# A GIN graph layer followed by a top-two mixture-of-experts feed-forward layer

A Trainium2 kernel in raw Bass, and a series of changes to it. Each change is traced through the code, then its result is given.

The kernel splits each batch into two tiles of 512 rows and runs one program per engine, with all order between engines given by counting semaphores. For tile t, with T = 2b + h, `at(t, n, more)` is n·T + more, so each wait names an event by its running count. SP moves data, the tensor engine runs matmuls and transposes into eight PSUM banks, the scalar engine evacuates and activates, the vector engine does LayerNorm, routing, gating and the final sum, and gpsimd adds the diagonal, takes reciprocal roots and broadcasts gates. The expert phase of tile t is interleaved with the graph and routing phases of the next tile. Gates go from `gT` by DMA into `gate_row`, by broadcast into `gate_all`, then into `h2e`, while results leave through `y`; several of these semaphores start one step ahead through an initial `sem_inc`.

## The inputs

The reference program's inputs, by name, type and shape:

~~~text
x: float32 [8, 1024, 128]
adj: float32 [8, 1024, 1024]
L0_gnn_eps: float32 [1]
L0_gnn_W1: float32 [128, 256]
L0_gnn_b1: float32 [256]
L0_gnn_W2: float32 [256, 128]
L0_gnn_b2: float32 [128]
L0_ffn_router_w1: float32 [128, 64]
L0_ffn_router_b1: float32 [64]
L0_ffn_router_w2: float32 [64, 6]
L0_ffn_router_b2: float32 [6]
L0_ffn_expert_w1: float32 [6, 128, 128]
L0_ffn_expert_b1: float32 [6, 128]
L0_ffn_expert_w2: float32 [6, 128, 128]
L0_ffn_expert_b2: float32 [6, 128]
L0_ffn_expert_w3: float32 [6, 128, 128]
L0_ffn_expert_b3: float32 [6, 128]
~~~

## The kernel

This version passes the check below.

~~~python
from contextlib import ExitStack
import concourse.bass as bass
from concourse import mybir
F32 = mybir.dt.float32
F32R = mybir.dt.float32r
ALU = mybir.AluOpType
ACT = mybir.ActivationFunctionType
AX = mybir.AxisListType.X
P = 128
TN = 512
KT = TN // P
LN_EPS = 1e-5
SEL = 32
def build(nc, x, adj, eps, W1, b1, W2, b2, rw1, rb1, rw2, rb2, ew1, eb1, ew2, eb2, ew3, eb3, out):
    B, N, D = x.shape
    HID = W1.shape[1]
    NH = HID // P
    RH = rw1.shape[1]
    E = ew1.shape[0]
    HALVES = N // TN
    TILES = B * HALVES
    Q = 4
    MB = N // (Q * 32)
    RB = TN // 32
    QC = N // Q
    assert D == P and HALVES == 2 and RH <= P and E * 4 <= SEL
    ctx = ExitStack()
    with ctx:
        def sb(name, shape, dt=F32):
            return ctx.enter_context(nc.sbuf_tensor(name, shape, dt))
        def sem(name):
            return ctx.enter_context(nc.semaphore(name))
        ident = sb("ident", [P, P])
        eps_eye = sb("eps_eye", [P, Q, 32])
        eps_col = sb("eps_col", [P, 1])
        half_neg = sb("half_neg", [P, MB])
        first = sb("first", [P, E])
        zero_col = sb("zero_col", [P, 1])
        W1_raw = sb("W1_raw", [P, HID])
        W1_hi, W1_lo = sb("W1_hi", [P, HID], F32R), sb("W1_lo", [P, HID], F32R)
        W2_sb = sb("W2_sb", [P, NH, P])
        bias_rows = sb("bias_rows", [32, P])
        bias_cols = sb("bias_cols", [P, 32])
        cols, i = {}, 0
        for name, n in (("b1", NH), ("b2", 1), ("rb1", 1), ("eb1", E), ("eb2", E), ("eb3", E)):
            cols[name] = bias_cols[:, i:i + n], slice(i, i + n)
            i += n
        assert i <= 32
        b1_col, b2_col, rb1_col, eb1_col, eb2_col, eb3_col = (c for c, _ in cols.values())
        rw1_raw = sb("rw1_raw", [P, P])
        rw1_hi, rw1_lo = sb("rw1_hi", [P, P], F32R), sb("rw1_lo", [P, P], F32R)
        rw2_sb = sb("rw2_sb", [P, E])
        rb2_row = sb("rb2_row", [P, E])
        e1_raw = sb("e1_raw", [P, E, P])
        e1_hi, e1_lo = sb("e1_hi", [P, E, P], F32R), sb("e1_lo", [P, E, P], F32R)
        e2_sb = sb("e2_sb", [P, E, P])
        e3_sb = sb("e3_sb", [P, E, P])
        neg_eb2 = sb("neg_eb2", [P, E])
        cT = sb("cT", [P, E])
        cT_hi = sb("cT_hi", [P, E], F32R)
        cT_stack = sb("cT_stack", [P, P])
        c_stack = sb("c_stack", [P, P], F32R)
        diag_step = QC + 32
        raw = sb("raw", [P, 2, RB * QC + MB * 32])
        adjT = sb("adjT", [P, 2, MB, TN])
        x_perm = sb("x_perm", [P, MB, P])
        xn = sb("xn", [P, MB, P])
        x_nat = sb("x_nat", [P, 2, KT, P])
        bn1 = sb("bn1", [P, MB, 6])
        mv1 = sb("mv1", [P, MB, 2])
        ve1 = sb("ve1", [P, MB])
        rstd1 = sb("rstd1", [P, MB])
        hT_hi, hT_lo = sb("hT_hi", [P, TN], F32R), sb("hT_lo", [P, TN], F32R)
        h1T = sb("h1T", [P, NH, TN])
        goT = sb("goT", [P, TN])
        x2 = sb("x2", [P, 2, KT, P])
        bn2 = sb("bn2", [P, KT, 6])
        mv2 = sb("mv2", [P, KT, 2])
        ve2 = sb("ve2", [P, KT])
        rstd2 = sb("rstd2", [P, KT])
        xn2 = sb("xn2", [P, KT, P])
        xT_hi, xT_lo = sb("xT_hi", [P, 2, TN], F32R), sb("xT_lo", [P, 2, TN], F32R)
        rhT = sb("rhT", [P, TN])
        lg, lgd, ex, pr, pr2 = (sb(n, [P, KT, E]) for n in ("lg", "lgd", "ex", "pr", "pr2"))
        tie, top1, top2, g1, g2 = (sb(n, [P, KT, E]) for n in ("tie", "top1", "top2", "g1", "g2"))
        mx, sm, m1, m2, kk, dm, ed, den, w1, w2 = (
            sb(n, [P, KT]) for n in ("mx", "sm", "m1", "m2", "kk", "dm", "ed", "den", "w1", "w2"))
        gate_hi = sb("gate_hi", [P, KT, E], F32R)
        gates = sb("gates", [P, KT, P])
        gT_stack = sb("gT_stack", [P, TN], F32R)
        gT = sb("gT", [SEL, TN])
        gate_row = sb("gate_row", [1, E, TN])
        gate_all = sb("gate_all", [P, E, TN])
        h1e = sb("h1e", [P, 2, TN])
        h2e = sb("h2e", [P, 2, TN])
        accT = sb("accT", [P, TN])
        y = sb("y", [P, 2, KT, P])
        bank = [ctx.enter_context(nc.psum_tensor(f"bank{i}", [P, TN], F32)) for i in range(8)]
        z1, z2, acc = bank[0:2], bank[2:4], bank[4]
        FA, FB, FC = bank[5:8]
        s_w = sem("weights_in")
        s_apart = sem("waits_passed")
        s_ident = sem("identity")
        s_setup = sem("setup_dve")
        s_setup_pe = sem("setup_pe")
        s_ready = sem("constants_ready")
        s_raw = [sem("adj_in_even"), sem("adj_in_odd")]
        s_xp = sem("x_perm_in")
        s_xnat = [sem("x_nat_in_even"), sem("x_nat_in_odd")]
        s_out = [sem("y_out_even"), sem("y_out_odd")]
        s_diag = sem("diagonal_added")
        s_tp = sem("adj_transposed")
        s_ln1 = sem("ln1_steps")
        s_ve1 = sem("var1_ready")
        s_rstd1 = sem("rstd1_ready")
        s_xn = sem("xn_ready")
        s_agg = sem("agg_done")
        s_hhi = sem("h_hi_ready")
        s_hlo = sem("h_lo_ready")
        s_g1 = sem("gin1_done")
        s_h1 = sem("h1_ready")
        s_g2 = sem("gin2_done")
        s_go = sem("gin_out_ready")
        s_tr = sem("gin_out_in_rows")
        s_ln2 = sem("ln2_steps")
        s_ve2 = sem("var2_ready")
        s_rstd2 = sem("rstd2_ready")
        s_xn2 = sem("xn2_ready")
        s_tr2 = sem("xn2_transposed")
        s_xhi = sem("xT_hi_ready")
        s_xlo = sem("xT_lo_ready")
        s_rt = sem("router1_done")
        s_rh = sem("router_hidden_ready")
        s_lg = sem("logits_done")
        s_rs = sem("routing_steps")
        s_ex = sem("exp_done")
        s_gates = sem("gates_ready")
        s_gt = sem("gates_transposed")
        s_gte = sem("gates_copied")
        s_grow = sem("gate_row_in")
        s_gb = sem("gates_broadcast")
        s_z1 = sem("expert1_done")
        s_h1e = sem("expert_h1_ready")
        s_z2 = sem("expert2_done")
        s_h2e = sem("expert_h2_ready")
        s_l3 = sem("expert3_done")
        s_acc = sem("experts_summed")
        s_acce = sem("acc_copied")
        s_ft = sem("acc_in_rows")
        s_fin = sem("y_ready")
        def after(t, ahead):
            b, h = t
            return b + (h + ahead) // 2, (h + ahead) % 2
        def at(t, per_tile, more=0):
            b, h = t
            return b * (2 * per_tile) + (per_tile * h + more)
        def over_tiles(engine, body):
            with engine.Fori(0, B - 1) as b:
                body((b, 0), True, True)
                body((b, 1), True, True)
            body((B - 1, 0), True, False)
            body((B - 1, 1), False, False)
        def wait_apart(engine, semaphore, value):
            engine.wait_ge(semaphore, value)
            engine.sem_inc(s_apart)
        class Steps:
            def __init__(self, engine, semaphore, base):
                self.engine, self.semaphore, self.base, self.n = engine, semaphore, base, 0
            def then(self, instruction, apart=False):
                instruction.then_inc(self.semaphore, 1)
                self.n += 1
                if apart:
                    wait_apart(self.engine, self.semaphore, self.base + self.n)
                else:
                    self.engine.wait_ge(self.semaphore, self.base + self.n)
        WEIGHT_LOADS = 7 + 8
        block = ctx.enter_context(nc.Block())
        @block.sync
        def _(sp):
            def load_adj(t):
                b, h = t
                src = adj[b, h * TN:(h + 1) * TN, :].rearrange("(k i) (q c) -> q i k c", i=32, q=Q)
                for q in range(Q):
                    dst = raw[32 * q:32 * q + 32, h, 0:RB * QC].rearrange("p (k c) -> p k c", c=QC)
                    sp.dma_start(dst, src[q]).then_inc(s_raw[h], 16)
            def load_x_perm(b):
                src = x[b].rearrange("(q m j) d -> q j m d", q=Q, m=MB)
                for q in range(Q):
                    sp.dma_start(x_perm[32 * q:32 * q + 32, :, :], src[q]).then_inc(s_xp, 16)
            def load_x_nat(t):
                b, h = t
                sp.dma_start(x_nat[:, h], x[b, h * TN:(h + 1) * TN, :].rearrange("(k p) d -> p k d", p=P)) \
                    .then_inc(s_xnat[h], 16)
            for h in range(2):
                sp.sem_inc(s_out[h], 16)
            load_x_perm(0)
            load_adj((0, 0))
            loads = [
                (eps_col[:, :], eps.rearrange("(a n) -> a n", a=1).broadcast_to([P, 1])),
                (W1_raw[:, :], W1),
                (W2_sb[:, :, :], W2.rearrange("(c p) n -> p c n", p=P)),
                (rb2_row[:, :], rb2.rearrange("(a n) -> a n", a=1).broadcast_to([P, E])),
                (e1_raw[:, :, :], ew1.rearrange("e d h -> d e h")),
                (e2_sb[:, :, :], ew2.rearrange("e d h -> d e h")),
                (e3_sb[:, :, :], ew3.rearrange("e d h -> d e h")),
            ]
            for dst, src in loads:
                sp.dma_start(dst, src).then_inc(s_w, 16)
            sp.wait_ge(s_setup, 3)
            sp.dma_start(rw1_raw[:, 0:RH], rw1).then_inc(s_w, 16)
            rows = {name: bias_rows[where, :] for name, (_, where) in cols.items()}
            sp.dma_start(rows["b1"], b1.rearrange("(c p) -> c p", p=P)).then_inc(s_w, 16)
            sp.dma_start(rows["b2"], b2.rearrange("(a p) -> a p", a=1)).then_inc(s_w, 16)
            sp.dma_start(rows["rb1"][:, 0:RH], rb1.rearrange("(a p) -> a p", a=1)).then_inc(s_w, 16)
            for name, rows_in in (("eb1", eb1), ("eb2", eb2), ("eb3", eb3)):
                sp.dma_start(rows[name], rows_in).then_inc(s_w, 16)
            sp.dma_start(rw2_sb[0:RH, :], rw2).then_inc(s_w, 16)
            load_x_nat((0, 0))
            load_adj((0, 1))
            load_x_nat((0, 1))
            def tile(t, front, prep):
                b, h = t
                if prep:
                    wait_apart(sp, s_tp, at(t, MB, MB))
                    load_adj(after(t, 2))
                    if h == 0:
                        wait_apart(sp, s_xn, b + 1)
                        load_x_perm(b + 1)
                    wait_apart(sp, s_xn2, at(t, 1, 1))
                    load_x_nat(after(t, 2))
                wait_apart(sp, s_gte, at(t, 2, 2))
                wait_apart(sp, s_gb, at(t, E, 1))
                sp.dma_start(gate_row[0:1, :, :], gT[3 * E:4 * E, :]).then_inc(s_grow, 16)
                wait_apart(sp, s_fin, at(t, 1, 2))
                sp.dma_start(out[b, h * TN:(h + 1) * TN, :].rearrange("(k p) d -> p k d", p=P), y[:, h]) \
                    .then_inc(s_out[h], 16)
            over_tiles(sp, tile)
            for h in range(2):
                sp.wait_ge(s_out[h], 16 * B + 16)
        @block.gpsimd
        def _(pool):
            nc.gpsimd.memset(ident[:, :], 0.0).then_inc(s_ident, 1)
            nc.gpsimd.memset(half_neg[:, :], -0.5).then_inc(s_ident, 1)
            pool.wait_ge(s_ident, 2)
            nc.gpsimd.affine_select(out=ident[:, :], in_=ident[:, :], compare_op=ALU.not_equal, fill=1.0,
                                    base=0, pattern=[[-1, P]], channel_multiplier=1).then_inc(s_ident, 1)
            def add_diagonal(t):
                b, h = t
                pool.wait_ge(s_raw[h], b * (16 * Q) + 16 * Q)
                for q in range(2 * h, 2 * h + 2):
                    at0 = (q - 2 * h) * MB * QC
                    d = raw[:, h, at0:at0 + MB * diag_step].rearrange("p (m f) -> p m f", f=diag_step)[:, :, 0:32]
                    e = eps_eye[:, q, :].unsqueeze(1).broadcast_to([P, MB, 32])
                    nc.gpsimd.tensor_tensor(d, d, e, ALU.add).then_inc(s_diag, 1)
            def rsqrt1(b):
                pool.wait_ge(s_ve1, b + 1)
                nc.gpsimd.tensor_tensor(rstd1[:, :], ve1[:, :], half_neg[:, :], ALU.pow).then_inc(s_rstd1, 1)
            def rsqrt2(t):
                pool.wait_ge(s_ve2, at(t, 1, 1))
                nc.gpsimd.tensor_tensor(rstd2[:, :], ve2[:, :], half_neg[:, 0:KT], ALU.pow).then_inc(s_rstd2, 1)
            pool.sem_inc(s_gb, 1)
            rsqrt1(0)
            pool.wait_ge(s_ready, 1)
            add_diagonal((0, 0))
            add_diagonal((0, 1))
            rsqrt2((0, 0))
            def tile(t, front, prep):
                b, h = t
                pool.wait_ge(s_grow, at(t, 16, 16))
                wait_apart(pool, s_h2e, at(t, E, 1))
                for e in range(E):
                    nc.gpsimd.partition_broadcast(gate_all[:, e, :], gate_row[0:1, e, :], P).then_inc(s_gb, 1)
                if prep:
                    add_diagonal(after(t, 2))
                if front:
                    rsqrt2(after(t, 1))
                if prep and h == 0:
                    rsqrt1(b + 1)
            over_tiles(pool, tile)
        def ln_stats(dve, steps, bn, mv, ve, src, n):
            for k in range(n):
                last = nc.vector.bn_stats(bn[:, k, :], src[:, k, :])
            steps.then(last, apart=True)
            for k in range(n):
                last = nc.vector.bn_aggr(mv[:, k, :], bn[:, k, :])
            steps.then(last)
            return nc.vector.tensor_scalar(ve[:, :], mv[:, :, 1], LN_EPS, None, ALU.add)
        LN_STEPS = 2
        ROUTE_STEPS, ROUTE_LESS_MAX, ROUTE_LESS_TOP = 25, 3, 14
        @block.vector
        def _(dve):
            def split(dst_hi, dst_lo, src):
                nc.vector.tensor_copy(dst_hi, src).then_inc(s_setup, 1)
                split.n += 1
                dve.wait_ge(s_setup, split.n)
                return nc.vector.tensor_tensor(dst_lo, src, dst_hi.bitcast(F32), ALU.subtract)
            dve.sem_inc(s_h2e, 1)
            dve.sem_inc(s_fin, 1)
            nc.vector.memset(rw1_raw[:, :], 0.0).then_inc(s_setup, 1)
            nc.vector.memset(bias_rows[:, :], 0.0).then_inc(s_setup, 1)
            nc.vector.memset(rw2_sb[:, :], 0.0).then_inc(s_setup, 1)
            nc.vector.memset(gates[:, :, :], 0.0).then_inc(s_setup, 1)
            nc.vector.memset(cT_stack[:, :], 0.0).then_inc(s_setup, 1)
            for e in range(E):
                nc.vector.memset(first[:, e:e + 1], float(E - e)).then_inc(s_setup, 1)
            split.n = 5 + E
            def transpose_adj(t, m0, m1):
                b, h = t
                for m in range(m0, m1):
                    if m == 0:
                        dve.wait_ge(s_diag, at(t, 2, 2))
                        if not (isinstance(b, int) and b == 0):
                            dve.wait_ge(s_agg, at(t, 1, -1))
                    src = raw[:, h, 0:RB * QC].rearrange("p (k m j) -> p m k j", m=MB, j=32)[:, m]
                    nc.vector.transpose(adjT[:, h, m, :].rearrange("p (k i) -> p k i", i=32), src) \
                        .then_inc(s_tp, 1)
            def ln1_stats(b):
                dve.wait_ge(s_xp, b * (16 * Q) + 16 * Q)
                steps = Steps(dve, s_ln1, b * LN_STEPS)
                ln_stats(dve, steps, bn1, mv1, ve1, x_perm, MB).then_inc(s_ve1, 1)
            def ln1_norm(b):
                dve.wait_ge(s_rstd1, b + 1)
                if not (isinstance(b, int) and b == 0):
                    dve.wait_ge(s_agg, b * 2)
                for m in range(MB):
                    last = nc.vector.tensor_scalar(xn[:, m, :], x_perm[:, m, :], mv1[:, m, 0:1],
                                                   rstd1[:, m:m + 1], ALU.subtract, ALU.mult)
                last.then_inc(s_xn, 1)
            def h_lo(t):
                dve.wait_ge(s_hhi, at(t, 1, 1))
                nc.vector.tensor_tensor(hT_lo[:, :], FA[:, :], hT_hi[:, :].bitcast(F32), ALU.subtract) \
                    .then_inc(s_hlo, 1)
            def x_lo(t):
                dve.wait_ge(s_xhi, at(t, 1, 1))
                nc.vector.tensor_tensor(xT_lo[:, t[1], :], FC[:, :], xT_hi[:, t[1], :].bitcast(F32),
                                        ALU.subtract).then_inc(s_xlo, 1)
            def residual_and_stats(t):
                b, h = t
                dve.wait_ge(s_tr, at(t, 1, 1))
                dve.wait_ge(s_xnat[h], b * 16 + 16)
                steps = Steps(dve, s_ln2, at(t, LN_STEPS + 1))
                steps.then(nc.vector.tensor_tensor(x2[:, h].rearrange("p k d -> p (k d)"), FB[:, :],
                                                   x_nat[:, h].rearrange("p k d -> p (k d)"), ALU.add))
                ln_stats(dve, steps, bn2, mv2, ve2, x2[:, h], KT).then_inc(s_ve2, 1)
                assert steps.n == LN_STEPS + 1
            def norm2(t):
                h = t[1]
                dve.wait_ge(s_rstd2, at(t, 1, 1))
                for k in range(KT):
                    last = nc.vector.tensor_scalar(xn2[:, k, :], x2[:, h, k, :], mv2[:, k, 0:1],
                                                   rstd2[:, k:k + 1], ALU.subtract, ALU.mult)
                last.then_inc(s_xn2, 1)
            def expert_gate(t, e):
                dve.wait_ge(s_z2, at(t, E, e + 1))
                dve.wait_ge(s_gb, at(t, E, e + 2))
                if e >= 2:
                    dve.wait_ge(s_l3, at(t, E, e - 1))
                nc.vector.scalar_tensor_tensor(out=h2e[:, e % 2, :], in0=z2[e % 2][:, :],
                                               scalar=neg_eb2[:, e:e + 1], in1=gate_all[:, e, :],
                                               op0=ALU.max, op1=ALU.mult).then_inc(s_h2e, 1)
            def finish(t):
                b, h = t
                dve.wait_ge(s_ft, at(t, 1, 1))
                dve.wait_ge(s_out[h], b * 16 + 16)
                nc.vector.tensor_tensor(y[:, h].rearrange("p k d -> p (k d)"), FB[:, :],
                                        x2[:, h].rearrange("p k d -> p (k d)"), ALU.add).then_inc(s_fin, 1)
            def wide(v):
                return v.unsqueeze(2).broadcast_to([P, KT, E])
            def route(t, between=None):
                TT, v = nc.vector.tensor_tensor, nc.vector
                steps = Steps(dve, s_rs, at(t, ROUTE_STEPS))
                dve.wait_ge(s_lg, at(t, 1, 1))
                firsts = first[:, :].unsqueeze(1).broadcast_to([P, KT, E])
                bias = rb2_row[:, :].unsqueeze(1).broadcast_to([P, KT, E])
                steps.then(TT(lg[:, :, :], FB[:, 0:KT * E].rearrange("p (k e) -> p k e", e=E), bias, ALU.add))
                steps.then(v.reduce_max(mx[:, :], lg[:, :, :], AX))
                steps.then(TT(lgd[:, :, :], lg[:, :, :], wide(mx[:, :]), ALU.subtract))
                if between is not None:
                    between()
                dve.wait_ge(s_ex, at(t, 2, 1))
                steps.then(v.reduce_sum(sm[:, :], ex[:, :, :], AX))
                steps.then(v.reciprocal(den[:, :], sm[:, :]))
                steps.then(TT(pr[:, :, :], ex[:, :, :], wide(den[:, :]), ALU.mult))
                steps.then(v.reduce_max(m1[:, :], pr[:, :, :], AX))
                def pick(dst, probs, top):
                    steps.then(TT(tie[:, :, :], probs, wide(top), ALU.is_equal))
                    steps.then(TT(tie[:, :, :], tie[:, :, :], firsts, ALU.mult))
                    steps.then(v.reduce_max(kk[:, :], tie[:, :, :], AX))
                    return TT(dst, tie[:, :, :], wide(kk[:, :]), ALU.is_equal)
                steps.then(pick(top1[:, :, :], pr[:, :, :], m1[:, :]))
                steps.then(v.scalar_tensor_tensor(out=pr2[:, :, :], in0=top1[:, :, :], scalar=-4.0,
                                                  in1=pr[:, :, :], op0=ALU.mult, op1=ALU.add))
                steps.then(v.reduce_max(m2[:, :], pr2[:, :, :], AX))
                steps.then(TT(dm[:, :], m2[:, :], m1[:, :], ALU.subtract))
                steps.then(pick(top2[:, :, :], pr2[:, :, :], m2[:, :]))
                return steps
            def route_end(t, steps):
                TT, v = nc.vector.tensor_tensor, nc.vector
                dve.wait_ge(s_ex, at(t, 2, 2))
                steps.then(v.tensor_scalar(den[:, :], ed[:, :], 1.0, None, ALU.add))
                steps.then(v.reciprocal(w1[:, :], den[:, :]))
                steps.then(TT(w2[:, :], ed[:, :], w1[:, :], ALU.mult))
                steps.then(TT(g1[:, :, :], top1[:, :, :], wide(w1[:, :]), ALU.mult))
                steps.then(TT(g2[:, :, :], top2[:, :, :], wide(w2[:, :]), ALU.mult))
                steps.then(TT(gates[:, :, 3 * E:4 * E], g1[:, :, :], g2[:, :, :], ALU.add))
                steps.then(v.tensor_copy(gate_hi[:, :, :], gates[:, :, 3 * E:4 * E]))
                v.tensor_copy(gates[:, :, 0:E], gate_hi[:, :, :].bitcast(F32))
                v.tensor_copy(gates[:, :, 2 * E:3 * E], gate_hi[:, :, :].bitcast(F32))
                TT(gates[:, :, E:2 * E], gates[:, :, 3 * E:4 * E], gate_hi[:, :, :].bitcast(F32),
                   ALU.subtract).then_inc(s_gates, 1)
                assert steps.n == ROUTE_STEPS, steps.n
            ln1_stats(0)
            dve.wait_ge(s_w, 16 * WEIGHT_LOADS)
            dve.wait_ge(s_setup, split.n)
            dve.wait_ge(s_ident, 3)
            nc.vector.tensor_scalar(eps_col[:, :], eps_col[:, :], 1.0, None, ALU.add).then_inc(s_setup, 1)
            split.n += 1
            dve.wait_ge(s_setup, split.n)
            nc.vector.tensor_scalar(eps_eye[:, :, :].rearrange("p q j -> p (q j)"), ident[:, :], eps_col[:, 0:1], None, ALU.mult) \
                .then_inc(s_ready, 1)
            ln1_norm(0)
            dve.wait_ge(s_setup_pe, 1)
            nc.vector.tensor_copy(bias_cols[:, :], FC[:, 0:32]).then_inc(s_setup, 1)
            split.n += 1
            dve.wait_ge(s_setup, split.n)
            nc.vector.tensor_scalar(neg_eb2[:, :], eb2_col, -1.0, None, ALU.mult).then_inc(s_ready, 1)
            split(W1_hi[:, :], W1_lo[:, :], W1_raw[:, :])
            split(rw1_hi[:, :], rw1_lo[:, :], rw1_raw[:, :])
            split(e1_hi[:, :, :], e1_lo[:, :, :], e1_raw[:, :, :])
            dve.wait_ge(s_setup_pe, 2)
            nc.vector.tensor_tensor(cT[:, :], FC[:, 0:E], eb3_col, ALU.add).then_inc(s_setup, 1)
            split.n += 1
            dve.wait_ge(s_setup, split.n)
            split(cT_hi[:, :], cT_stack[:, 2 * E:3 * E], cT[:, :])
            nc.vector.tensor_copy(cT_stack[:, 0:E], cT_hi[:, :].bitcast(F32))
            nc.vector.tensor_copy(cT_stack[:, E:2 * E], cT_hi[:, :].bitcast(F32)).then_inc(s_ready, 1)
            dve.wait_ge(s_setup_pe, 3)
            nc.vector.tensor_copy(c_stack[:, :], FC[:, 0:P]).then_inc(s_ready, 1)
            transpose_adj((0, 0), 0, MB)
            h_lo((0, 0))
            transpose_adj((0, 1), 0, MB)
            residual_and_stats((0, 0))
            norm2((0, 0))
            x_lo((0, 0))
            route_end((0, 0), route((0, 0)))
            def tile(t, front, prep):
                b, h = t
                f, p2 = after(t, 1), after(t, 2)
                if front:
                    h_lo(f)
                expert_gate(t, 0)
                if prep:
                    transpose_adj(p2, 0, 2)
                expert_gate(t, 1)
                if prep:
                    transpose_adj(p2, 2, 3)
                expert_gate(t, 2)
                if prep:
                    transpose_adj(p2, 3, 4)
                if front:
                    residual_and_stats(f)
                expert_gate(t, 3)
                if front:
                    norm2(f)
                if prep:
                    transpose_adj(p2, 4, 5)
                expert_gate(t, 4)
                if prep:
                    if h == 0:
                        ln1_stats(b + 1)
                    transpose_adj(p2, 5, 6)
                if front:
                    x_lo(f)
                expert_gate(t, 5)
                if prep:
                    if h == 0:
                        ln1_norm(b + 1)
                    transpose_adj(p2, 6, MB)
                if front:
                    steps = route(f, lambda: finish(t))
                    route_end(f, steps)
                else:
                    finish(t)
            over_tiles(dve, tile)
        @block.scalar
        def _(act):
            def h_hi(t):
                act.wait_ge(s_agg, at(t, 1, 1))
                nc.scalar.activation(hT_hi[:, :], FA[:, :], ACT.Copy).then_inc(s_hhi, 1)
            def h1(t):
                for c in range(NH):
                    act.wait_ge(s_g1, at(t, NH, c + 1))
                    nc.scalar.activation(h1T[:, c, :], (FB, FC)[c][:, :], ACT.Relu, bias=b1_col[:, c:c + 1]) \
                        .then_inc(s_h1, 1)
            def gin_out(t):
                act.wait_ge(s_g2, at(t, 1, 1))
                nc.scalar.activation(goT[:, :], FA[:, :], ACT.Identity, bias=b2_col[:, 0:1]).then_inc(s_go, 1)
            def x_hi(t):
                act.wait_ge(s_tr2, at(t, 1, 1))
                nc.scalar.activation(xT_hi[:, t[1], :], FC[:, :], ACT.Copy).then_inc(s_xhi, 1)
            def router_hidden(t):
                act.wait_ge(s_rt, at(t, 1, 1))
                nc.scalar.activation(rhT[:, :], FA[:, :], ACT.Relu, bias=rb1_col[:, 0:1]).then_inc(s_rh, 1)
            def exps(t):
                act.wait_ge(s_rs, at(t, ROUTE_STEPS, ROUTE_LESS_MAX))
                nc.scalar.activation(ex[:, :, :], lgd[:, :, :], ACT.Exp).then_inc(s_ex, 1)
                act.wait_ge(s_rs, at(t, ROUTE_STEPS, ROUTE_LESS_TOP))
                nc.scalar.activation(ed[:, :], dm[:, :], ACT.Exp).then_inc(s_ex, 1)
            def copy_gates(t):
                act.wait_ge(s_gt, at(t, 1, 1))
                nc.scalar.activation(gT_stack[:, :], FC[:, :], ACT.Copy).then_inc(s_gte, 1)
                act.wait_ge(s_gb, at(t, E, 1))
                nc.scalar.activation(gT[:, :], FC[0:SEL, :], ACT.Copy).then_inc(s_gte, 1)
            def expert_h1(t, e):
                act.wait_ge(s_z1, at(t, E, e + 1))
                if e >= 2:
                    act.wait_ge(s_z2, at(t, E, e - 1))
                nc.scalar.activation(h1e[:, e % 2, :], z1[e % 2][:, :], ACT.Relu, bias=eb1_col[:, e:e + 1]) \
                    .then_inc(s_h1e, 1)
            def copy_acc(t):
                act.wait_ge(s_acc, at(t, 1, 1))
                nc.scalar.activation(accT[:, :], acc[:, :], ACT.Copy).then_inc(s_acce, 1)
            act.wait_ge(s_ready, 2)
            h_hi((0, 0))
            h1((0, 0))
            gin_out((0, 0))
            x_hi((0, 0))
            router_hidden((0, 0))
            exps((0, 0))
            expert_h1((0, 0), 0)
            def tile(t, front, prep):
                f = after(t, 1)
                copy_gates(t)
                if front:
                    h_hi(f)
                expert_h1(t, 1)
                if front:
                    h1(f)
                expert_h1(t, 2)
                if front:
                    gin_out(f)
                expert_h1(t, 3)
                expert_h1(t, 4)
                expert_h1(t, 5)
                if front:
                    x_hi(f)
                    router_hidden(f)
                copy_acc(t)
                if front:
                    exps(f)
                    expert_h1(f, 0)
            over_tiles(act, tile)
        @block.tensor
        def _(pe):
            mm = nc.tensor.matmul
            def three_pass(dst, w_hi, w_lo, m_hi, m_lo):
                mm(dst, w_lo, m_hi, start=True, stop=False)
                mm(dst, w_hi, m_lo, start=False, stop=False)
                return mm(dst, w_hi, m_hi, start=False, stop=True)
            def aggregate(t, m0, m1):
                b, h = t
                if m0 == 0 and h == 0:
                    pe.wait_ge(s_xn, b + 1)
                for m in range(m0, m1):
                    pe.wait_ge(s_tp, at(t, MB, m + 1))
                    last = mm(FA[:, :], xn[:, m, :], adjT[:, h, m, :], start=(m == 0), stop=(m == MB - 1))
                if m1 == MB:
                    last.then_inc(s_agg, 1)
            def gin1(t):
                pe.wait_ge(s_hlo, at(t, 1, 1))
                for c in range(NH):
                    w = slice(c * P, (c + 1) * P)
                    three_pass((FB, FC)[c][:, :], W1_hi[:, w], W1_lo[:, w], hT_hi[:, :], hT_lo[:, :]) \
                        .then_inc(s_g1, 1)
            def gin2(t):
                for c in range(NH):
                    pe.wait_ge(s_h1, at(t, NH, c + 1))
                    last = mm(FA[:, :], W2_sb[:, c, :], h1T[:, c, :], start=(c == 0), stop=(c == NH - 1))
                last.then_inc(s_g2, 1)
            def transposes(dst, src):
                for k in range(KT):
                    last = nc.tensor.transpose(dst[:, k * P:(k + 1) * P], src(k), ident[:, :])
                return last
            def gin_out_rows(t):
                pe.wait_ge(s_go, at(t, 1, 1))
                transposes(FB, lambda k: goT[:, k * P:(k + 1) * P]).then_inc(s_tr, 1)
            def xn2_transposed(t):
                pe.wait_ge(s_xn2, at(t, 1, 1))
                transposes(FC, lambda k: xn2[:, k, :]).then_inc(s_tr2, 1)
            def router1(t):
                h = t[1]
                pe.wait_ge(s_xlo, at(t, 1, 1))
                three_pass(FA[:, :], rw1_hi[:, :], rw1_lo[:, :], xT_hi[:, h, :], xT_lo[:, h, :]).then_inc(s_rt, 1)
            def logits(t):
                pe.wait_ge(s_rh, at(t, 1, 1))
                for k in range(KT):
                    last = mm(FB[:, k * E:(k + 1) * E], rhT[:, k * P:(k + 1) * P], rw2_sb[:, :],
                              start=True, stop=True)
                last.then_inc(s_lg, 1)
            def gates_transposed(t):
                pe.wait_ge(s_gates, at(t, 1, 1))
                transposes(FC, lambda k: gates[:, k, :]).then_inc(s_gt, 1)
            def expert1(t, e):
                h = t[1]
                if e >= 2:
                    pe.wait_ge(s_h1e, at(t, E, e - 1))
                three_pass(z1[e % 2][:, :], e1_hi[:, e, :], e1_lo[:, e, :], xT_hi[:, h, :], xT_lo[:, h, :]) \
                    .then_inc(s_z1, 1)
            def expert2(t, e):
                pe.wait_ge(s_h1e, at(t, E, e + 1))
                if e >= 2:
                    pe.wait_ge(s_h2e, at(t, E, e))
                mm(z2[e % 2][:, :], e2_sb[:, e, :], h1e[:, e % 2, :], start=True, stop=True).then_inc(s_z2, 1)
            def expert3(t, e):
                pe.wait_ge(s_h2e, at(t, E, e + 2))
                mm(acc[:, :], e3_sb[:, e, :], h2e[:, e % 2, :], start=(e == 0), stop=False).then_inc(s_l3, 1)
            def expert_biases(t):
                pe.wait_ge(s_gte, at(t, 2, 1))
                mm(acc[:, :], c_stack[:, :], gT_stack[:, :], start=False, stop=True).then_inc(s_acc, 1)
            def acc_rows(t):
                pe.wait_ge(s_acce, at(t, 1, 1))
                transposes(FB, lambda k: accT[:, k * P:(k + 1) * P]).then_inc(s_ft, 1)
            pe.wait_ge(s_ident, 3)
            pe.wait_ge(s_w, 16 * WEIGHT_LOADS)
            nc.tensor.transpose(FC[:, 0:32], bias_rows[:, :], ident[0:32, 0:32]).then_inc(s_setup_pe, 1)
            pe.wait_ge(s_ready, 2)
            for e in range(E):
                last = mm(FC[:, e:e + 1], e3_sb[:, e, :], eb2_col[:, e:e + 1], start=True, stop=True)
            last.then_inc(s_setup_pe, 1)
            pe.wait_ge(s_ready, 3)
            nc.tensor.transpose(FC[:, 0:P], cT_stack[:, :], ident[:, :]).then_inc(s_setup_pe, 1)
            aggregate((0, 0), 0, MB)
            pe.wait_ge(s_ready, 4)
            gin1((0, 0))
            gin2((0, 0))
            gin_out_rows((0, 0))
            xn2_transposed((0, 0))
            router1((0, 0))
            logits((0, 0))
            expert1((0, 0), 0)
            def tile(t, front, prep):
                f = after(t, 1)
                if front:
                    aggregate(f, 0, 6)
                gates_transposed(t)
                if front:
                    aggregate(f, 6, MB)
                expert1(t, 1)
                expert2(t, 0)
                if front:
                    pe.wait_ge(s_fin, at(t, 1, 1))
                    pe.wait_ge(s_gte, at(t, 2, 2))
                    gin1(f)
                expert1(t, 2)
                expert2(t, 1)
                expert3(t, 0)
                if front:
                    gin2(f)
                expert1(t, 3)
                expert2(t, 2)
                expert3(t, 1)
                if front:
                    gin_out_rows(f)
                expert1(t, 4)
                expert2(t, 3)
                expert3(t, 2)
                expert1(t, 5)
                expert2(t, 4)
                expert3(t, 3)
                if front:
                    xn2_transposed(f)
                expert2(t, 5)
                expert3(t, 4)
                if front:
                    router1(f)
                expert3(t, 5)
                expert_biases(t)
                if front:
                    logits(f)
                    expert1(f, 0)
                    pe.wait_ge(s_rs, at(f, ROUTE_STEPS, 1))
                acc_rows(t)
            over_tiles(pe, tile)
_INS = ["x", "adj", "L0_gnn_eps", "L0_gnn_W1", "L0_gnn_b1", "L0_gnn_W2", "L0_gnn_b2",
        "L0_ffn_router_w1", "L0_ffn_router_b1", "L0_ffn_router_w2", "L0_ffn_router_b2",
        "L0_ffn_expert_w1", "L0_ffn_expert_b1", "L0_ffn_expert_w2", "L0_ffn_expert_b2",
        "L0_ffn_expert_w3", "L0_ffn_expert_b3"]
def kernel(**inputs):
    import numpy as np
    import concourse.bacc as bacc
    from concourse.bass_utils import run_bass_kernel_spmd
    nc = bacc.Bacc("TRN2", target_bir_lowering=False, num_devices=1)
    arrays, args = {}, []
    for name in _INS:
        a = np.ascontiguousarray(inputs[name])
        arrays[name] = a
        args.append(nc.dram_tensor(name, a.shape, mybir.dt.from_np(a.dtype), kind="ExternalInput").ap())
    y = nc.dram_tensor("y_out", arrays["x"].shape, F32, kind="ExternalOutput").ap()
    build(nc, *args, y)
    r = run_bass_kernel_spmd(nc, [arrays], core_ids=[0])
    return r.results[0]["y_out"]
~~~

## The check

Each version is built for the chip and then run in the instruction-level simulator with its race detector on. The run must end, and the outputs must be finite and agree with the reference within bounds. A version can fail by a data race (a PSUM bank conflict among them), a semaphore race, a deadlock, NaN or inf, wrong values, a read of memory that it has not written, or a refusal by the build. The simulator fills memory that was never written with NaN and refuses most reads of bytes that still belong to an earlier tile.

## Change 1, to the kernel above

~~~diff
--- before.py
+++ after.py
@@ -509,7 +509,7 @@
             def copy_gates(t):
                 act.wait_ge(s_gt, at(t, 1, 1))
                 nc.scalar.activation(gT_stack[:, :], FC[:, :], ACT.Copy).then_inc(s_gte, 1)
-                act.wait_ge(s_gb, at(t, E, 1))
+                act.wait_ge(s_grow, at(t, 16))
                 nc.scalar.activation(gT[:, :], FC[0:SEL, :], ACT.Copy).then_inc(s_gte, 1)
             def expert_h1(t, e):
                 act.wait_ge(s_z1, at(t, E, e + 1))
~~~

In `copy_gates`, the wait ahead of the write to `gT` now counts `s_grow` to `at(t, 16)` instead of `s_gb` to `at(t, E, 1)`. Two things are to be checked: whether the previous tile's DMA from `gT` into `gate_row` has finished when `gT` is overwritten, and whether `s_grow` reaches `at(t, 16)` without the current tile's own `gate_row` load.

Each tile issues one load, `sp.dma_start(gate_row[0:1, :, :], gT[3 * E:4 * E, :]).then_inc(s_grow, 16)`, and that load is the only reader of `gT`. `s_grow` has no start value, so 16·T equals the increments of the loads of tiles 0 to T − 1. SP issues tile T's load behind `wait_apart(sp, s_gte, at(t, 2, 2))`, whose last increment comes from the copy into `gT` itself, so that load cannot fill the count early. The Trainium skill, on its page "DMA: Bandwidth & Descriptors", says the full 16 means all data landed. The previous load has therefore finished with `gT` before the overwrite.

At T = 0 the target is 0 and the wait passes. For T > 0 the load of tile T − 1 needs `s_gte` at 2·T, from that tile's own `copy_gates`, and `s_gb` at (T − 1)·E + 1, from earlier broadcasts. Neither depends on tile T's copy, so no circle forms. `gate_row` keeps its own guard in `wait_apart(sp, s_gb, at(t, E, 1))`.

Verdict: it passes the check.

Result: the version passed the check.

## Change 2, to the kernel above

~~~diff
--- before.py
+++ after.py
@@ -229,9 +229,9 @@
                     wait_apart(sp, s_xn2, at(t, 1, 1))
                     load_x_nat(after(t, 2))
                 wait_apart(sp, s_gte, at(t, 2, 2))
-                wait_apart(sp, s_gb, at(t, E, 1))
+                wait_apart(sp, s_gb, at(t, E))
                 sp.dma_start(gate_row[0:1, :, :], gT[3 * E:4 * E, :]).then_inc(s_grow, 16)
-                wait_apart(sp, s_fin, at(t, 1, 2))
+                wait_apart(sp, s_fin, at(t, 1, 1))
                 sp.dma_start(out[b, h * TN:(h + 1) * TN, :].rearrange("(k p) d -> p k d", p=P), y[:, h]) \
                     .then_inc(s_out[h], 16)
             over_tiles(sp, tile)
@@ -361,7 +361,8 @@
             def finish(t):
                 b, h = t
                 dve.wait_ge(s_ft, at(t, 1, 1))
-                dve.wait_ge(s_out[h], b * 16 + 16)
+                if not (isinstance(b, int) and b == 0):
+                    dve.wait_ge(s_out[h], b * 16)
                 nc.vector.tensor_tensor(y[:, h].rearrange("p k d -> p (k d)"), FB[:, :],
                                         x2[:, h].rearrange("p k d -> p (k d)"), ALU.add).then_inc(s_fin, 1)
             def wide(v):
@@ -609,10 +610,10 @@
             def expert2(t, e):
                 pe.wait_ge(s_h1e, at(t, E, e + 1))
                 if e >= 2:
-                    pe.wait_ge(s_h2e, at(t, E, e))
+                    pe.wait_ge(s_h2e, at(t, E, e - 1))
                 mm(z2[e % 2][:, :], e2_sb[:, e, :], h1e[:, e % 2, :], start=True, stop=True).then_inc(s_z2, 1)
             def expert3(t, e):
-                pe.wait_ge(s_h2e, at(t, E, e + 2))
+                pe.wait_ge(s_h2e, at(t, E, e + 1))
                 mm(acc[:, :], e3_sb[:, e, :], h2e[:, e % 2, :], start=(e == 0), stop=False).then_inc(s_l3, 1)
             def expert_biases(t):
                 pe.wait_ge(s_gte, at(t, 2, 1))
@@ -648,7 +649,7 @@
                 expert1(t, 1)
                 expert2(t, 0)
                 if front:
-                    pe.wait_ge(s_fin, at(t, 1, 1))
+                    pe.wait_ge(s_fin, at(t, 1))
                     pe.wait_ge(s_gte, at(t, 2, 2))
                     gin1(f)
                 expert1(t, 2)
~~~

The change lowers several waits on `s_gb`, `s_fin`, `s_out` and `s_h2e` by one event and leaves the initial `sem_inc` calls and the remaining waits as printed. Two things are to be checked: whether `expert3` reads `h2e[:, e % 2, :]` only after `expert_gate(t, e)` has written it, and whether the store of `y[:, h]` is issued only after `finish(t)` has written it.

`dve.sem_inc(s_h2e, 1)` puts 1 on the semaphore before any gate, and each `expert_gate` adds 1. `expert3(t, e)` now waits for T·E + e + 1, of which only T·E + e are gates, so the last gate counted is e − 1. At T = 0, e = 0 the start value alone meets the wait, and nothing orders that matmul behind the write of `h2e[:, 0, :]`.

`dve.sem_inc(s_fin, 1)` remains too. On the first tile SP waits for `at(t, 1, 1)`, which is 1 and is met before any `finish`. Once `s_gte` is 2, SP starts the `gate_row` load and then the store, which reads `y[:, 0]`. Its first writer, `finish`, waits on `s_ft` from `acc_rows`, the end of the tensor engine's tile.

The store comes before the `h2e` fault. `expert3(t, 0)` also lies behind `s_gte` at 2, and then behind `h_hi(f)`, `h_lo(f)`, the matmuls of `gin1(f)`, `expert1(t, 2)` and `expert2(t, 1)`. The store thus reads bytes of `y` never written.

Verdict: it reads memory that it has not written, or goes out of bounds.

Result: the version read memory that it had not written, or went out of bounds.

~~~text
RuntimeError: Attempt to read data for sbuf tensor y (id: 84) accessed memory that's uninitialized
~~~

## Change 3, on top of change 1

~~~diff
--- before.py
+++ after.py
@@ -191,8 +191,6 @@
                 b, h = t
                 sp.dma_start(x_nat[:, h], x[b, h * TN:(h + 1) * TN, :].rearrange("(k p) d -> p k d", p=P)) \
                     .then_inc(s_xnat[h], 16)
-            for h in range(2):
-                sp.sem_inc(s_out[h], 16)
             load_x_perm(0)
             load_adj((0, 0))
             loads = [
@@ -229,14 +227,14 @@
                     wait_apart(sp, s_xn2, at(t, 1, 1))
                     load_x_nat(after(t, 2))
                 wait_apart(sp, s_gte, at(t, 2, 2))
-                wait_apart(sp, s_gb, at(t, E, 1))
+                wait_apart(sp, s_gb, at(t, E))
                 sp.dma_start(gate_row[0:1, :, :], gT[3 * E:4 * E, :]).then_inc(s_grow, 16)
-                wait_apart(sp, s_fin, at(t, 1, 2))
+                wait_apart(sp, s_fin, at(t, 1, 1))
                 sp.dma_start(out[b, h * TN:(h + 1) * TN, :].rearrange("(k p) d -> p k d", p=P), y[:, h]) \
                     .then_inc(s_out[h], 16)
             over_tiles(sp, tile)
             for h in range(2):
-                sp.wait_ge(s_out[h], 16 * B + 16)
+                sp.wait_ge(s_out[h], 16 * B)
         @block.gpsimd
         def _(pool):
             nc.gpsimd.memset(ident[:, :], 0.0).then_inc(s_ident, 1)
@@ -258,7 +256,6 @@
             def rsqrt2(t):
                 pool.wait_ge(s_ve2, at(t, 1, 1))
                 nc.gpsimd.tensor_tensor(rstd2[:, :], ve2[:, :], half_neg[:, 0:KT], ALU.pow).then_inc(s_rstd2, 1)
-            pool.sem_inc(s_gb, 1)
             rsqrt1(0)
             pool.wait_ge(s_ready, 1)
             add_diagonal((0, 0))
@@ -267,7 +264,7 @@
             def tile(t, front, prep):
                 b, h = t
                 pool.wait_ge(s_grow, at(t, 16, 16))
-                wait_apart(pool, s_h2e, at(t, E, 1))
+                wait_apart(pool, s_h2e, at(t, E))
                 for e in range(E):
                     nc.gpsimd.partition_broadcast(gate_all[:, e, :], gate_row[0:1, e, :], P).then_inc(s_gb, 1)
                 if prep:
@@ -294,8 +291,6 @@
                 split.n += 1
                 dve.wait_ge(s_setup, split.n)
                 return nc.vector.tensor_tensor(dst_lo, src, dst_hi.bitcast(F32), ALU.subtract)
-            dve.sem_inc(s_h2e, 1)
-            dve.sem_inc(s_fin, 1)
             nc.vector.memset(rw1_raw[:, :], 0.0).then_inc(s_setup, 1)
             nc.vector.memset(bias_rows[:, :], 0.0).then_inc(s_setup, 1)
             nc.vector.memset(rw2_sb[:, :], 0.0).then_inc(s_setup, 1)
@@ -352,7 +347,7 @@
                 last.then_inc(s_xn2, 1)
             def expert_gate(t, e):
                 dve.wait_ge(s_z2, at(t, E, e + 1))
-                dve.wait_ge(s_gb, at(t, E, e + 2))
+                dve.wait_ge(s_gb, at(t, E, e + 1))
                 if e >= 2:
                     dve.wait_ge(s_l3, at(t, E, e - 1))
                 nc.vector.scalar_tensor_tensor(out=h2e[:, e % 2, :], in0=z2[e % 2][:, :],
@@ -361,7 +356,8 @@
             def finish(t):
                 b, h = t
                 dve.wait_ge(s_ft, at(t, 1, 1))
-                dve.wait_ge(s_out[h], b * 16 + 16)
+                if not (isinstance(b, int) and b == 0):
+                    dve.wait_ge(s_out[h], b * 16)
                 nc.vector.tensor_tensor(y[:, h].rearrange("p k d -> p (k d)"), FB[:, :],
                                         x2[:, h].rearrange("p k d -> p (k d)"), ALU.add).then_inc(s_fin, 1)
             def wide(v):
@@ -609,10 +605,10 @@
             def expert2(t, e):
                 pe.wait_ge(s_h1e, at(t, E, e + 1))
                 if e >= 2:
-                    pe.wait_ge(s_h2e, at(t, E, e))
+                    pe.wait_ge(s_h2e, at(t, E, e - 1))
                 mm(z2[e % 2][:, :], e2_sb[:, e, :], h1e[:, e % 2, :], start=True, stop=True).then_inc(s_z2, 1)
             def expert3(t, e):
-                pe.wait_ge(s_h2e, at(t, E, e + 2))
+                pe.wait_ge(s_h2e, at(t, E, e + 1))
                 mm(acc[:, :], e3_sb[:, e, :], h2e[:, e % 2, :], start=(e == 0), stop=False).then_inc(s_l3, 1)
             def expert_biases(t):
                 pe.wait_ge(s_gte, at(t, 2, 1))
@@ -648,7 +644,7 @@
                 expert1(t, 1)
                 expert2(t, 0)
                 if front:
-                    pe.wait_ge(s_fin, at(t, 1, 1))
+                    pe.wait_ge(s_fin, at(t, 1))
                     pe.wait_ge(s_gte, at(t, 2, 2))
                     gin1(f)
                 expert1(t, 2)
~~~

The change removes the initial `sem_inc` calls on `s_out`, `s_gb`, `s_h2e` and `s_fin` and lowers waits on these semaphores by the same amounts. Two things are to be checked: whether every wait on `s_gb` and `s_h2e` still names the event it named before, and whether `finish` writes `y[:, h]` only after the previous batch's store from it has landed.

`s_gb` and `s_h2e` each gain E per tile and now start at 0. SP waits for `at(t, E)`, which is all broadcasts of earlier tiles. `expert_gate` waits for T·E + e + 1, which ends with broadcast e. Gpsimd waits for `s_h2e` at T·E, all earlier gates. `expert2` waits for T·E + e − 1, which ends with gate e − 2, the last reader of `z2[e % 2]`. `expert3` waits for T·E + e + 1, which ends with gate e. `copy_gates` counts `s_grow` and needs no `s_gb`. Each target fell by the 1 that was removed, so each names the same event.

Each half receives one store per batch, worth 16. `finish` waits for `b * 16`, exactly the b stores before it, and batch b's store is issued only after this `finish`. At b = 0 there is no earlier store. SP's last wait, `16 * B`, takes all B stores.

For `s_fin`, SP's T + 1 counts `finish(t)` and the tensor engine's T counts the previous one, which read `FB` before `gin1(f)` rewrites it.

Verdict: it passes the check.

Result: the version passed the check.

## Change 4, on top of change 3

~~~diff
--- before.py
+++ after.py
@@ -256,6 +256,7 @@
             def rsqrt2(t):
                 pool.wait_ge(s_ve2, at(t, 1, 1))
                 nc.gpsimd.tensor_tensor(rstd2[:, :], ve2[:, :], half_neg[:, 0:KT], ALU.pow).then_inc(s_rstd2, 1)
+            pool.sem_inc(s_gb, 1)
             rsqrt1(0)
             pool.wait_ge(s_ready, 1)
             add_diagonal((0, 0))
~~~

The change adds one increment of `s_gb` on the gpsimd engine before `rsqrt1(0)` and alters no wait. Two things are to be checked: whether `expert_gate(t, e)` reads `gate_all[:, e, :]` only after the broadcast for that expert has completed, and whether the load into `gate_row` starts only after all of the previous tile's broadcasts have read it.

In the version it starts from, `s_gb` begins at 0 and `expert_gate(t, e)` waits for `at(t, E, e + 1)`, that is T·E + e + 1 broadcasts. With `pool.sem_inc(s_gb, 1)` ahead of `rsqrt1(0)`, the same value is reached after T·E + e broadcasts, one short of its own. At T = 0, e = 0 the target is 1 and stands before any `partition_broadcast`. The other wait of this gate, on `s_z2`, comes from `expert2(t, 0)`, which does not depend on `gate_all`.

After the copy into `gT`, the vector engine needs the rest of `aggregate(f)` and `expert2(t, 0)` on the tensor engine, `h_hi(f)` on ACT and its own `h_lo(f)` to pass this gate, and none of these waits for a broadcast. The first broadcast needs the `gate_row` load first, and the Trainium skill's page "DMA: Bandwidth & Descriptors" gives a DMA about 2 µs of fixed cost. The gate therefore reads `gate_all[:, 0, :]` while it is still unwritten.

The load into `gate_row` waits for T·E, a count that `s_gb` alone now reaches with broadcast 5 of the previous tile outstanding. The load still follows that broadcast through `s_gte`, `s_gt`, `s_gates` and the `s_rstd2` of `rsqrt2`, which gpsimd issues after the previous tile's broadcasts, so the fault is the gate's, met in the first tile.

Verdict: it reads memory that it has not written, or goes out of bounds.

Result: the version read memory that it had not written, or went out of bounds.

~~~text
RuntimeError: Attempt to read data for sbuf tensor gate_all (id: 80) accessed memory that's uninitialized
~~~

## Change 5, on top of change 3

~~~diff
--- before.py
+++ after.py
@@ -234,7 +234,7 @@
                     .then_inc(s_out[h], 16)
             over_tiles(sp, tile)
             for h in range(2):
-                sp.wait_ge(s_out[h], 16 * B)
+                sp.wait_ge(s_out[h], 16 * B + 16)
         @block.gpsimd
         def _(pool):
             nc.gpsimd.memset(ident[:, :], 0.0).then_inc(s_ident, 1)
@@ -347,7 +347,7 @@
                 last.then_inc(s_xn2, 1)
             def expert_gate(t, e):
                 dve.wait_ge(s_z2, at(t, E, e + 1))
-                dve.wait_ge(s_gb, at(t, E, e + 1))
+                dve.wait_ge(s_gb, at(t, E, e + 2))
                 if e >= 2:
                     dve.wait_ge(s_l3, at(t, E, e - 1))
                 nc.vector.scalar_tensor_tensor(out=h2e[:, e % 2, :], in0=z2[e % 2][:, :],
@@ -605,10 +605,10 @@
             def expert2(t, e):
                 pe.wait_ge(s_h1e, at(t, E, e + 1))
                 if e >= 2:
-                    pe.wait_ge(s_h2e, at(t, E, e - 1))
+                    pe.wait_ge(s_h2e, at(t, E, e))
                 mm(z2[e % 2][:, :], e2_sb[:, e, :], h1e[:, e % 2, :], start=True, stop=True).then_inc(s_z2, 1)
             def expert3(t, e):
-                pe.wait_ge(s_h2e, at(t, E, e + 1))
+                pe.wait_ge(s_h2e, at(t, E, e + 2))
                 mm(acc[:, :], e3_sb[:, e, :], h2e[:, e % 2, :], start=(e == 0), stop=False).then_inc(s_l3, 1)
             def expert_biases(t):
                 pe.wait_ge(s_gte, at(t, 2, 1))
@@ -644,7 +644,7 @@
                 expert1(t, 1)
                 expert2(t, 0)
                 if front:
-                    pe.wait_ge(s_fin, at(t, 1))
+                    pe.wait_ge(s_fin, at(t, 1, 1))
                     pe.wait_ge(s_gte, at(t, 2, 2))
                     gin1(f)
                 expert1(t, 2)
~~~

The change raises the waits on `s_gb` in `expert_gate`, `s_h2e` in `expert2` and `expert3`, `s_fin` in the tensor engine's `tile`, and the final `s_out` wait by one event each. Two things are to be checked: whether `s_gb` can reach `at(t, E, e + 2)` at the last expert of a tile, and whether `s_out[h]` can reach `16 * B + 16`.

`s_gb` gains 6 per tile from a start of 0, so tile T's broadcasts bring it to 6·T + 6. Gate 5 now waits for 6·T + 7, the first broadcast of the next tile. Gpsimd issues that one behind `wait_apart(pool, s_h2e, at(t, E))`, which counts gate 5 itself, so the wait can never be met. `s_out[h]` gains 16 from each of B stores and stops at 16·B, so `16 * B + 16` is out of reach too.

Another circle closes earlier, in the first tile. The tensor engine issues `expert2(t, 0)` and then stands at `pe.wait_ge(s_fin, at(t, 1, 1))`, target 1, with `s_fin` at 0. The first increment comes from `finish`, which the vector engine calls inside `route(f, lambda: finish(t))`, behind all six gates. Gate 0 passes on `s_z2` = 1. Gate 1 needs `s_z2` = 2, from `expert2(t, 1)`, which stands after the `s_fin` wait on the tensor engine. Each engine waits for the other, and gate 5 and the final wait are never reached.

Verdict: it deadlocks.

Result: the version deadlocked.

~~~text
DeadlockException: Deadlock detected!
simulate(): machine quiescent with 7 timeline(s) still parked — deadlock:
  Core 0: DVE waits for PE, PE waits for DVE.
  The program has branches, so an instruction said to be still to come may never run.
  Core 0: DVE is stuck at I-536 (RegisterAlu, just before kernel.py:353): expert2_done (Sem146) is 1 and must be >= 2. PE I-1446 (Matmult, kernel.py:609) adds 1 on each pass of its loop, and PE is stuck in that loop at I-1952; 23 more instructions would add to it.
  Core 0: PE is stuck at I-1952 (FusedRegOps, just before kernel.py:553): y_ready (Sem152) is 0 and must be >= 1. DVE I-664 (TensorTensor, kernel.py:361) would add 1, but comes 79 instructions after I-536, where DVE is stuck; 3 more instructions would add to it.
[cut]
~~~

## Change 6, to the kernel above

~~~diff
--- before.py
+++ after.py
@@ -236,7 +236,7 @@
                     .then_inc(s_out[h], 16)
             over_tiles(sp, tile)
             for h in range(2):
-                sp.wait_ge(s_out[h], 16 * B + 16)
+                sp.wait_ge(s_out[h], 16 * B)
         @block.gpsimd
         def _(pool):
             nc.gpsimd.memset(ident[:, :], 0.0).then_inc(s_ident, 1)
~~~

The change lowers the sync engine's final wait on each `s_out[h]` from `16 * B + 16` to `16 * B` and leaves the other uses of `s_out` as printed. Two things are to be checked: whether `finish` still overwrites `y[:, h]` only after the earlier store from it has landed, and whether the run ends only after every store into `out` has landed.

`sp.sem_inc(s_out[h], 16)` starts each semaphore at 16, and every batch's store from `y[:, h]` adds 16. `finish` still waits for `b * 16 + 16`, the start value plus the b stores of earlier batches. The store of batch b is issued only after this `finish` raises `s_fin`, so it cannot fill the count. The overwrite of `y[:, h]` stays behind the earlier store.

B stores bring `s_out[h]` to 16·B + 16. The final wait asks for 16·B, which is the start value plus B − 1 stores. That value already stands when the last store is issued, because `finish` of batch B − 1 waited for (B − 1)·16 + 16 = 16·B before it wrote `y`. SP therefore passes both final waits directly after issuing the last stores, and issue is not completion. No other line waits on `s_out` beyond 16·B.

For each half the last store's 16 increments are observed by no engine, and the program can end with those rows of `out` still in flight.

Verdict: it fails with a semaphore race.

Result: the version failed with a semaphore race.

~~~text
SemaphoreRace: The program ends on core 0 but no engine of the core is ordered after these semaphore increments. Wait for each on core 0 before the program ends (a plain Pool drain also waits for Pool's own DMAs):
  semaphore $111 y_out_even: SP (I-222) (incremented it to 144)
  semaphore $112 y_out_odd: SP (I-230) (incremented it to 144)
~~~
